# A change to a kernel

A Trainium2 kernel in raw Bass. Each change is traced through the code before it is run; then its result is given, and at the end why.

## The inputs

The reference program's inputs, by name, type and shape:

~~~text
x: float32 [6250, 128]
src: int32 [200000]
dst: int32 [200000]
edge_attr_3: float32 [200000, 3]
edge_type_50: int32 [200000]
edge_weight: float32 [200000]
L0_gnn_bases: float32 [4, 128, 128]
L0_gnn_comps: float32 [50, 4]
L0_gnn_alpha: float32 [50, 1]
L1_gnn_W_up0: float32 [32, 32]
L1_gnn_W_up1: float32 [32, 32]
L1_gnn_mlp_w0: float32 [8, 64]
L1_gnn_mlp_b0: float32 [64]
L1_gnn_mlp_w1: float32 [64, 64]
L1_gnn_mlp_b1: float32 [64]
L1_gnn_mlp_w2: float32 [64, 128]
L1_gnn_mlp_b2: float32 [128]
L1_gnn_W_out0: float32 [64, 32]
L1_gnn_W_out1: float32 [64, 32]
~~~

## The kernel

This version passes the check below. Parts that the changes do not touch are left out, as marked.

~~~python
import numpy as np
import concourse.bass as bass
import concourse.mybir as mybir
from contextlib import ExitStack
F32, BF16, I32 = mybir.dt.float32, mybir.dt.bfloat16, mybir.dt.int32
ALU = mybir.AluOpType
ACT = mybir.ActivationFunctionType
AXX = mybir.AxisListType.X
P = 128
D = 128
NODES = 6250
NT = -(-NODES // P) + 1
NPAD = NT * P
EDGES = 200000
TPS = 4
# ... lines 16 to 32 stand in the diff
MUL = 32
GSLOT = 4
GSLOT0 = 2
CHUNK = 16
NCH = TILES // CHUNK
EPS = 1e-5
DB = 5
SQ3 = 3.0 ** 0.5
def build(nc, a, out):
    ctx = ExitStack()
    with ctx:
        def sb(name, shape, dt=F32):
            return ctx.enter_context(nc.sbuf_tensor(name, shape, dt))
        def ps(name, shape, dt=F32):
            return ctx.enter_context(nc.psum_tensor(name, shape, dt))
        def sem(name):
            return ctx.enter_context(nc.semaphore(name))
        def dram(name, shape):
# ... lines 51 to 57 stand in the diff
        arena = sb("arena", [P, 12800])
        emb = arena
        rows_i = arena[:, 0:BLOCKS * 5 * P].bitcast(I32)
        src_rows = rows_i[:, 0:BLOCKS * P].rearrange("q (j e) -> q j e", j=BLOCKS)
        dst_rows = rows_i[:, BLOCKS * P:2 * BLOCKS * P].rearrange("q (j e) -> q j e", j=BLOCKS)
# ... lines 63 to 69 stand in the diff
        M0 = 2 * TPS * 2 * D
        hid0 = coef_mem[:, M0:M0 + 256]
# ... lines 72 to 84 left out
        wedge = gmem[:, 1024:2048].rearrange("p (s i x) -> p s i x", s=2, i=TPS)
        wsum = gmem[:, 2048:3072].rearrange("p (s x) -> p s x", s=2)
# ... lines 87 to 95 stand in the diff
        fold_in = arena[:, 0:2 * DB * 2 * D].rearrange("p (b t x) -> p b t x", b=2, t=DB)
        ulen, utmp = coef_mem[:, 0:COLS], coef_mem[:, COLS:2 * COLS]
        same = sb("same", [P, 2, TPS, P])
        zero = sb("zero", [P, 800])
        ident = sb("ident", [P, P])
        iota = sb("iota", [P, P])
# ... lines 102 to 110 stand in the diff
        flags = sb("flags", [1, 2], I32)
        st_edge = sb("st_edge", [P, RING, TPS, 6])
        gidx = sb("gidx", [P, RING, TPS], I32)
        sidx = sb("sidx", [P, TPS, TPS], I32)
# ... lines 115 to 125 left out
        ones = sb("ones", [P, P])
# ... lines 127 to 133 left out
        dinv = sb("dinv", [P, NT])
# ... lines 135 to 139 left out
        bank = [ps(f"bank{i}", [P, 512]) for i in range(8)]
# ... lines 141 to 143 left out
        zeroed = sem("zeroed")
# ... lines 145 to 149 left out
        hots, chunk_mm = sem("hots"), sem("chunk_mm")
        deg_mm, deg_row, deg_t = sem("deg_mm"), sem("deg_row"), sem("deg_t")
        vec_done, root_done = sem("vec_done"), sem("root_done")
        scale_done = sem("scale_done")
        wprep = sem("wprep")
        based, based_mm = sem("based"), sem("based_mm")
        ext_ok, ext_mm, viol_ok, viol_mm = sem("ext_ok"), sem("ext_mm"), sem("viol_ok"), sem("viol_mm")
        flag_ok = sem("flag_ok")
        typ_hots, coef_mm, coef_out = sem("typ_hots"), sem("coef_chunk_mm"), sem("coef_out")
        h_done, h_turned, hT_out, node_mm, node_ev = (sem(k) for k in ("h_done", "h_turned", "hT_out", "node_mm", "node_ev"))
# ... lines 160 to 168 stand in the diff
        pool_done = [sem("pool_done0"), sem("pool_done1")]
        st_out = sem("st_out")
        COUNTS = {
# ... lines 172 to 174 left out
            "f1": {"dve": "staged near_ok mids_ok", "pe": "h0_mm h1_mm w_mm summed", "act": "h0_ok h1_ok sum_ok", "pool": "let_go"},
            "g1": {"dve": "staged same_ok tmp_ok sidx_ok mids_ok", "pe": "spread ranked h0_mm h1_mm w_mm summed",
# ... lines 177 to 188 stand in the diff
                    eng.sem_inc(K[k][n], LEAD)
            for s in MORE[who]:
# ... lines 191 to 194 left out
        def steps(j, n):
            return j * RING + (n + LEAD)
        def hold(eng):
            eng.wait_ge(padded, 1)
# ... lines 199 to 209 left out
        def _(sp):
# ... lines 211 to 260 left out
            with sp.If(flag == 0):
# ... lines 262 to 264 left out
                    sp.wait_ge(F["summed"], steps(j, q - TPS + 1))
                    sp.dma_start(win[:, q % TPS, :], rows[bass.ds(node * NB, P), :]).then_inc(win_in[q % TPS], 16)
                def one_pass(j, loads):
                    for q in range(RING):
                        window(j, q)
                        if q % 4 == 3 and q // 4 < len(loads):
                            b = q // 4
                            sp.wait_ge(F["hot_ok"], steps(j, q + 1))
                            types(b, *loads[b])
                with sp.Fori(0, PASSES - 2) as j:
# ... lines 275 to 282 stand in the diff
                        sp.wait_ge(typ_hots, c * 2 + (b - 1 + LEAD))
                        types(b, c * (2 * TYPES) + b * TYPES)
                sp.wait_ge(typ_hots, NCH - 3 + LEAD)
# ... lines 286 to 310 stand in the diff
                sp.wait_ge(K["g1"]["w_mm"], STEPS + 1 + LEAD)
            sp.sem_inc(layer_done[1], 1)
            for k in range(NT // DB):
                if k >= 2:
                    sp.wait_ge(fold_c, (k - 1) * DB + LEAD)
                sp.dma_start(fold_in[:, k % 2, :, :], acc1[k * DB * P:(k + 1) * DB * P, :].rearrange("(t p) d -> p t d", p=P)).then_inc(ld_fold[k % 2], 16)
# ... lines 317 to 323 left out
        def _(pool):
            start(pool, "pool")
            IX = bass.IndirectOffsetOnAxis
            def gather(k, tab, gat, slots, j, s):
                pool.wait_ge(K[k]["staged"], steps(j, s + 1))
                pool.sem_inc(K[k]["let_go"], 1)
                for i in range(TPS):
                    pool.indirect_dma_start(gat[:, s % slots, i, :], None, tab, IX(ap=gidx[:, s % RING, i:i + 1], axis=0)).then_inc(got[k][s % slots], 16)
            def add_step(k, j, q):
                S = K[k]
# ... lines 334 to 345 stand in the diff
                        r = (NT - 1) * P + n * (P // LEAD)
                        pool.dma_start(acc[r:r + P // LEAD, 0:D], zero[0:P // LEAD, 0:D]).then_inc(s, 16)
# ... lines 348 to 352 left out
            with pool.Else():
                G = K["g0"]
# ... lines 355 to 362 left out
                        pool.wait_ge(G["summed"], steps(j, q))
# ... lines 364 to 370 left out
            with pool.If(flag == 0):
                F = K["f1"]
                prime("f1", [acc1])
                for s in range(GSLOT - 1):
                    gather("f1", xtab, gat1, GSLOT, 0, s)
                with pool.Fori(0, PASSES) as j:
# ... lines 377 to 388 stand in the diff
            with pool.Else():
                G = K["g1"]
# ... lines 391 to 393 left out
                with pool.Fori(0, PASSES) as j:
                    for q in range(RING):
                        pool.wait_ge(G["summed"], steps(j, q))
                        gather("g1", xtab, gat1, GSLOT, j, q + GSLOT - 1)
                        pool.wait_ge(G["sidx_ok"], steps(j, q + 1))
                        pool.wait_ge(G["sum_ok"], steps(j, q + 1))
                        for i in range(TPS):
                            pool.wait_ge(added["g1"][0], j * (16 * RING * TPS) + 16 * (q * TPS + i + LEAD))
                            pool.sem_inc(G["let_go"], 1)
                            pool.indirect_dma_start(acc1, IX(ap=sidx[:, q % TPS, i:i + 1], axis=0), sum_out[:, q % 2, i, :], None,
                                                    compute_op=ALU.add).then_inc(added["g1"][0], 16)
                        pool.wait_ge(added["g1"][0], j * (16 * RING * TPS) + 16 * ((q + 1) * TPS + LEAD))
                        pool.sem_inc(G["out_free"], 1)
# ... lines 407 to 410 left out
        def _(act):
            start(act, "act")
            C = nc.scalar.copy
# ... lines 414 to 426 left out
            def node_rows(base, w):
                def norm(n, b):
                    hold(act)
                    act.wait_ge(h_turned, n + (base - 1 + LEAD))
                    nc.scalar.activation(hrow[:, b, :], xn[:, bass.ds(n, 1), :].rearrange("p o d -> p (o d)"), ACT.Relu,
                                         bias=nbias[:, bass.ds(n, 1)], scale=rstd[:, bass.ds(n, 1)]).then_inc(h_done, 1)
# ... lines 433 to 454 left out
            with act.If(flag == 0):
                F = K["f0"]
                with act.Fori(0, PASSES) as j:
                    for q in range(RING):
                        act.wait_ge(F["m_mm"], steps(j, q + 1))
# ... lines 460 to 466 stand in the diff
                    for b in range(2):
                        hold(act)
                        act.wait_ge(coef_mm, c * 2 + (b + 1 + LEAD))
                        C(coef_mem[:, bass.ds(c * (2 * CHUNK * NB) + b * CHUNK * NB, CHUNK * NB)], bank[b][:, 0:CHUNK * NB]).then_inc(coef_out, 1)
                act.wait_ge(coef_out, NCH + LEAD)
                G = K["g0"]
                with act.Fori(0, PASSES) as j:
                    for q in range(RING):
                        hold(act)
                        act.wait_ge(got["g0"][q % GSLOT0], j * (16 * TPS * RING // GSLOT0) + 16 * TPS * (q // GSLOT0 + 1))
                        for i in range(TPS):
                            for b in range(NB):
                                g = gat0[:, q % GSLOT0, i, b * D:(b + 1) * D]
# ... lines 480 to 497 stand in the diff
                act.wait_ge(S["h1_mm"], steps(j, n))
# ... lines 499 to 519 stand in the diff
                        for h in range(2):
                            last = C(sum_out[:, q % 2, 2 * h:2 * h + 2, :], bank[h][:, :].rearrange("p (i x) -> p i x", i=2))
                        last.then_inc(G["sum_ok"], 1)
            with act.Fori(0, NT // 2) as t:
                for b in range(2):
                    act.wait_ge(fold_t, t * 2 + (b + 1 + LEAD))
# ... lines 526 to 528 left out
        def _(dve):
            start(dve, "dve")
            own = [0]
            def link(ins):
                own[0] += 1
                ins.then_inc(dve_own, 1)
                dve.wait_ge(dve_own, own[0])
# ... lines 536 to 545 left out
            V.memset(w_o[:, :, :], 0.0)
# ... lines 547 to 552 stand in the diff
            ids = BLOCKS * P
            dve.wait_ge(ld_src, 48)
            V.tensor_copy(arena[:, 0:ids], rows_i[:, 0:ids]).then_inc(rows_ok, 1)
            dve.wait_ge(ld_dst, 48)
            V.tensor_copy(arena[:, ids:2 * ids], rows_i[:, ids:2 * ids]).then_inc(rows_ok, 1)
# ... lines 558 to 591 left out
            V.tensor_scalar(dinv[:, :], bank[3][:, 0:NT], 1.0, None, ALU.max).then_inc(vec_done, 1)
# ... lines 593 to 595 left out
            link(V.tensor_tensor(dinv[:, :], dinv[:, :], dpos[:, :], ALU.mult))
            link(V.tensor_tensor(rstd[:, :], rstd[:, :], dinv[:, :], ALU.mult))
# ... lines 598 to 629 stand in the diff
            link(V.tensor_scalar(table[:, :], table[:, :], alpha[:, 0:1], None, ALU.mult))
# ... lines 631 to 659 left out
            def same_rows(k, j, q):
                S, L = K[k], int(k[1])
# ... lines 662 to 664 left out
            def scatter_rows(k, j, q):
                S, L = K[k], int(k[1])
                dve.wait_ge(S["sidx_ok"], steps(j, q))
                dve.wait_ge(S["ranked"], steps(j, q + 1))
                V.tensor_scalar(dupd[:, :], bank[3][:, TPS * (q % 2):TPS * (q % 2) + TPS], pcol[:, 2:3], pcol[:, 3:4], ALU.is_gt, ALU.mult).then_inc(S["tmp_ok"], 1)
                dve.wait_ge(S["tmp_ok"], steps(j, q + 1))
                V.tensor_tensor(sidx[:, q % TPS, :], dupd[:, :], st_edge[:, q % RING, :, L], ALU.max).then_inc(S["sidx_ok"], 1)
            def stage0(k, j, s, rows):
                c0 = j * (RING * TPS) + s * TPS
                last = V.tensor_copy(st_edge[:, s % RING, :, 0:2], edge[:, bass.ds(c0, TPS), 0:2])
                if rows:
                    last = V.tensor_copy(gidx[:, s % RING, :], edge[:, bass.ds(c0, TPS), 1])
# ... lines 677 to 689 stand in the diff
                m = mid[:, q % 2, :, :]
                mc = m[:, :, 2 * MUL:].rearrange("p i (c k) -> p i c k", c=3)
                unit = st_edge[:, q % RING, :, 2:5].unsqueeze(3).to_broadcast([P, TPS, 3, MUL])
                done = j * RING + (q + 1)
                dve.wait_ge(got[k][q % GSLOT], j * (16 * TPS * RING // GSLOT) + 16 * TPS * (q // GSLOT + 1))
                V.tensor_tensor(vdot[:, :, :, :], gv, unit, ALU.mult).then_inc(own[0], 1)
# ... lines 696 to 707 left out
            with dve.If(flag == 0):
                F = K["f0"]
                def hot(j, s):
# ... lines 711 to 713 left out
                    dve.wait_ge(F["coef_mm"], steps(j, s - 1))
# ... lines 715 to 721 stand in the diff
                    cf = bank[6 + s % 2][:, 0:TPS * NB].rearrange("p (i b) -> p i b", b=NB)
                    V.tensor_tensor(wedge[:, s % 2, :, :].rearrange("p i (n b) -> p i n b", b=NB),
                                    near[:, s % 2, :, :].unsqueeze(3).to_broadcast([P, TPS, WIN, NB]),
                                    cf.unsqueeze(2).to_broadcast([P, TPS, WIN, NB]), ALU.mult).then_inc(F["le_ok"], 1)
# ... lines 726 to 732 left out
                scatter_rows("f0", 0, 0)
# ... lines 734 to 746 stand in the diff
                with dve.Fori(0, NCH // 2) as c:
                    for b in range(2):
                        dve.wait_ge(ld_typ[b], c * 16 + 16)
                        dve.wait_ge(coef_mm, c * 2 + (b - 1 + LEAD))
                        V.tensor_scalar(typ_hot[:, b, :], typ[:, b, :], pcol[0:64, 0:1], None, ALU.is_equal).then_inc(typ_hots, 1)
                dve.wait_ge(coef_mm, NCH + LEAD)
# ... lines 753 to 756 left out
                with dve.Fori(0, PASSES) as j:
                    for q in range(RING):
                        hold(dve)
# ... lines 760 to 789 stand in the diff
            link(V.tensor_tensor(gap, gap, gap, ALU.mult))
# ... lines 791 to 806 stand in the diff
                    dve.wait_ge(F["staged"], steps(j, s + 1))
                    V.tensor_tensor(near1[:, s % 2, :, :], iota[:, 0:WIN].unsqueeze(1).to_broadcast([P, TPS, WIN]),
                                    st_edge[:, s % RING, :, 5:6].to_broadcast([P, TPS, WIN]), ALU.is_equal).then_inc(F["near_ok"], 1)
                for s in range(GSLOT):
                    stage1("f1", 0, s)
                near_rows1(0, 0)
# ... lines 813 to 827 stand in the diff
                G = K["g1"]
                for s in range(GSLOT):
                    stage1("g1", 0, s)
                same_rows("g1", 0, 0)
# ... lines 832 to 837 stand in the diff
                        same_rows("g1", j, q + 1)
                        mids("g1", j, q)
                        dve.wait_ge(G["out_free"], steps(j, q - 2))
# ... lines 841 to 848 left out
        def _(pe):
            start(pe, "pe")
            T = nc.tensor
# ... lines 852 to 870 left out
            with pe.Fori(0, NCH // 2) as c:
                for b in range(2):
                    pe.wait_ge(hots, c * 2 + (b + 1 + LEAD))
                    for i in range(CHUNK):
                        last = T.matmul(bank[2][0:NT, 0:P], hi_hot[:, b, i, :], lo_hot[:, b, i, :], start=False, stop=False)
                    last.then_inc(chunk_mm, 1)
# ... lines 877 to 888 stand in the diff
                    pe.wait_ge(hT_out, n + (base - 1 + LEAD))
                    T.transpose(bank[6 + b][:, 0:P], hrow[:, b, :], ident[:, :]).then_inc(h_turned, 1)
                def prod(n, b):
                    pe.wait_ge(hT_out, n + (base + 1 + LEAD))
                    pe.wait_ge(node_ev, n + (base - 1 + LEAD))
# ... lines 894 to 901 left out
                    prod(NT - 2 + b, b)
# ... lines 903 to 911 stand in the diff
                S, L = K[k], int(k[1])
                pe.wait_ge(S["staged"], steps(j, q + 1))
                pe.wait_ge(S["same_ok"], steps(j, q))
# ... lines 915 to 917 left out
            def rank(k, j, q):
                S = K[k]
# ... lines 920 to 927 left out
                    pe.wait_ge(F["hot_ok"], steps(j, q + 1))
# ... lines 929 to 949 left out
                        pe.wait_ge(F["sum_ok"], steps(j, q - 1))
# ... lines 951 to 953 left out
            with pe.Else():
                G = K["g0"]
# ... lines 956 to 965 left out
                with pe.Fori(0, PASSES) as j:
                    for q in range(RING):
# ... lines 968 to 970 left out
                        pe.wait_ge(G["sum_ok"], steps(j, q - 1))
                        for i in range(TPS):
                            for b in range(NB):
                                last = T.matmul(bank[q % 2][:, i * D:(i + 1) * D], same[:, q % 2, i, :], gat0[:, q % GSLOT0, i, b * D:(b + 1) * D],
                                                start=(b == 0), stop=(b == NB - 1))
# ... lines 976 to 984 stand in the diff
                T.matmul(bank[6][:, 256:512], w_m1[:, :], hid0, start=True, stop=True).then_inc(S["h1_mm"], 1)
            def mlp_out(k, j, q):
                S = K[k]
                pe.wait_ge(S["mids_ok"], steps(j, q - 1))
# ... lines 989 to 993 left out
                last.then_inc(S["w_mm"], 1)
            with pe.If(flag == 0):
                F = K["f1"]
                mlp("f1", 0, 0)
# ... lines 998 to 1013 stand in the diff
                G = K["g1"]
                spread("g1", 0, 0)
# ... lines 1016 to 1025 left out
                        pe.wait_ge(G["sum_ok"], steps(j, q))
# ... lines 1027 to 1056 left out
def constants():
    p = np.arange(P)
    pcol = np.zeros((P, 8), np.float32)
    pcol[:, 0] = p
    pcol[:, 1] = 2.0 ** (63 - p)
    pcol[:, 2] = 2.5 * 2.0 ** (63 - p)
# ... lines 1063 to 1069 stand in the diff
    from concourse.bass_utils import run_bass_kernel_spmd
    nc = bacc.Bacc("TRN2", target_bir_lowering=False, num_devices=1)
# ... lines 1072 to 1077 left out
~~~

## The check

Each version is built for the chip and then run in the instruction-level simulator with its race detector on. The run must end, and the outputs must be finite and agree with the reference within bounds. A version can fail by a data race, a semaphore race, a deadlock, NaN or inf, wrong values, a read of memory that it has not written, or a refusal by the build. The simulator fills memory that was never written with NaN and refuses most reads of bytes that still belong to an earlier tile.

## Change 1, to the kernel above

~~~diff
--- before.py
+++ after.py
@@ -16,17 +16,18 @@
 RING = 8
 GROUPS = 16
 TILES = 1568
-TPG = TILES // GROUPS
 PASSES = TILES // (TPS * RING)
 STEPS = TILES // TPS
 BLOCKS = 13
 COLS = BLOCKS * P
 WIN = P // 4
 LEAD = 4
-EPG = TPG * P
+QUARTER = STEPS // 4
+STEP_EDGES = TPS * P
+ACCS = 2 * TPS
+EARLY = 8
 PAD_NODE = NODES
 NB = 4
-EMB_PARTS = [(n * 3200, (n + 1) * 3200) for n in range(4)]
 NREL = 50
 CENTERS = 8
 HID = 64
@@ -51,7 +52,7 @@
             return nc.dram_tensor(name, shape, F32, kind="Internal").ap()
         ytab = dram("ytab", [NPAD, NB * D])
         xtab = dram("xtab", [NPAD, D])
-        acc0 = [dram(f"acc0_{i}", [NPAD, D]) for i in range(TPS)]
+        acc0 = [dram(f"acc0_{i}", [NPAD, D]) for i in range(ACCS)]
         acc1 = dram("acc1", [NPAD, 2 * D])
         xn = sb("xn", [P, NT, D])
         edge = sb("edge", [P, COLS, 6])
@@ -63,7 +64,7 @@
         attr_rows = arena[:, 2 * BLOCKS * P:5 * BLOCKS * P].rearrange("q (j e) -> q j e", j=BLOCKS)
         TY0 = BLOCKS * 5 * P
         typ = arena[0:64, TY0:TY0 + 2 * CHUNK * P].bitcast(I32).rearrange("q (b e) -> q b e", b=2)
-        accin = arena[:, 0:2 * TPS * DB * D].rearrange("p (b r x) -> p b r x", b=2, r=TPS)
+        accin = arena[:, 0:2 * ACCS * DB * D].rearrange("p (b r x) -> p b r x", b=2, r=ACCS)
         coef_mem = sb("coef_mem", [P, COLS * NB])
         coef = coef_mem[:, :].rearrange("p (t b) -> p t b", b=NB)
         mid = coef_mem[:, 0:2 * TPS * 2 * D].rearrange("p (s i x) -> p s i x", s=2, i=TPS)
@@ -87,9 +88,9 @@
         win = gmem[:, 3072:3584].rearrange("p (s x) -> p s x", s=TPS)
         near = gmem[:, 3584:3840].rearrange("p (s i x) -> p s i x", s=2, i=TPS)
         near1 = coef_mem[:, M0 + 1408:M0 + 1664].rearrange("p (s i x) -> p s i x", s=2, i=TPS)
-        wbase1 = coef_mem[:, 0:TILES // 2]
-        wbase0 = coef_mem[:, 1024:1024 + STEPS]
-        emb_tmp = coef_mem[:, 0:3200]
+        wbase = coef_mem[:, 0:STEPS]
+        wgap = coef_mem[:, 512:512 + STEPS - QUARTER]
+        above = coef_mem[:, M0 + 1664:M0 + 1920]
         node_out = gmem[:, 0:2 * 512].rearrange("p (b x) -> p b x", b=2)
         sum_out = sb("sum_out", [P, 2, TPS, 2 * D])
         sum_out0 = sum_out[:, :, :, :].rearrange("p s i x -> p (s i x)").rearrange("p (s i x) -> p s i x", s=TPS, i=TPS)
@@ -102,9 +103,8 @@
         pcol = sb("pcol", [P, 8])
         lo_f = sum_out[:, :, :, :].rearrange("p s i x -> p (s i x)")[:, 0:COLS]
         hi_f = sb("hi_f", [P, COLS])
-        local0 = hi_f
         base_row = sb("base_row", [1, 400], I32)
-        fidx_all = sb("fidx_all", [P, STEPS // 2])
+        fidx_all = sb("fidx_all", [P, QUARTER])
         fidx = sb("fidx", [P, 4], I32)
         ext = sb("ext", [P, 8])
         ext_t = sb("ext_t", [8, 2])
@@ -160,9 +160,9 @@
         st_tab = [sem("st_tab0"), sem("st_tab1")]
         ld_acc = [sem("ld_acc0"), sem("ld_acc1")]
         acc_used, x_done = sem("acc_used"), sem("x_done")
-        blk = [sem(f"blk{n}") for n in range(4)]
+        blk = [sem(f"blk{n}") for n in range(5)]
         layer_in = sem("layer_in")
-        emb_ld, emb_v, emb_a = sem("emb_ld"), sem("emb_v"), sem("emb_a")
+        emb_ld, emb_ld2, emb_b, emb_v, emb_a, emb_ok = (sem(k) for k in ("emb_ld", "emb_ld2", "emb_b", "emb_v", "emb_a", "emb_ok"))
         ld_fold = [sem("ld_fold0"), sem("ld_fold1")]
         fold_t, fold_c, fold_mm = sem("fold_t"), sem("fold_c"), sem("fold_mm")
         layer_done = [sem("layer_done0"), sem("layer_done1")]
@@ -177,12 +177,13 @@
                    "act": "h0_ok h1_ok sum_ok", "pool": "out_free let_go"},
         }
         K = {k: {n: sem(f"{n}_{k}") for names in v.values() for n in names.split()} for k, v in COUNTS.items()}
-        added = {k: [sem(f"added{i}_{k}") for i in range(TPS if k in ("f0", "g0") else 1)] for k in K}
+        added0, added1 = [sem(f"added0_{i}") for i in range(ACCS)], [sem("added1")]
+        added = {"f0": added0, "g0": added0, "f1": added1, "g1": added1}
         got = {k: [sem(f"got{i}_{k}") for i in range(GSLOT0 if k == "g0" else GSLOT)] for k in ("g0", "f1", "g1")}
         win_in = [sem(f"win_in{i}") for i in range(TPS)]
-        mids_own = {k: [sem(f"mids_own{n}_{k}") for n in range(4)] for k in ("f1", "g1")}
-        MORE = {"pe": [chunk_mm, node_mm, h_turned, fold_t, fold_mm, coef_mm], "act": [hT_out, node_ev, coef_out, fold_c],
-                "dve": [x_done, acc_used, hots, typ_hots], "pool": [], "sp": []}
+        mids_own = [sem(f"mids_own{n}") for n in range(4)]
+        MORE = {"pe": [chunk_mm, node_mm, h_turned, fold_t, fold_mm, coef_mm], "act": [hT_out, node_ev, coef_out, fold_c, emb_a, emb_ok],
+                "dve": [x_done, acc_used, hots, typ_hots, emb_b, emb_v], "pool": [], "sp": []}
         def start(eng, who):
             for k, v in COUNTS.items():
                 for n in v.get(who, "").split():
@@ -275,8 +276,9 @@
                     one_pass(j, [(j * (2 * TYPES) + 2 * TYPES, TYPES), (j * (2 * TYPES) + 3 * TYPES, TYPES)])
                 one_pass(PASSES - 2, [((NCH - 2) * TYPES, TYPES), ((NCH - 1) * TYPES, LASTTYPES)])
                 one_pass(PASSES - 1, [(0, TYPES)])
-                for i in range(TPS):
-                    sp.wait_ge(added["f0"][i], 16 * (STEPS + LEAD))
+                sp.wait_ge(F["hot_ok"], STEPS + 2 + LEAD)
+                for i in range(ACCS):
+                    sp.wait_ge(added["f0"][i], 16 * (STEPS // 2 + LEAD))
             with sp.Else():
                 with sp.Fori(1, NCH // 2 - 1) as c:
                     for b in range(2):
@@ -286,25 +288,39 @@
                 types(0, (NCH - 2) * TYPES)
                 sp.wait_ge(typ_hots, NCH - 2 + LEAD)
                 types(1, (NCH - 1) * TYPES, LASTTYPES)
-                for i in range(TPS):
-                    sp.wait_ge(added["g0"][i], 16 * (STEPS + LEAD))
+                sp.wait_ge(typ_hots, NCH + LEAD)
+                for i in range(ACCS):
+                    sp.wait_ge(added["g0"][i], 16 * (STEPS // 2 + LEAD))
             sp.sem_inc(layer_done[0], 1)
             def bring(k, b):
-                for r in range(TPS):
+                for r in range(ACCS):
                     sp.dma_start(accin[:, b, r, :].rearrange("p (t d) -> p t d", t=DB),
                                  acc0[r][bass.ds(k * (DB * P), DB * P), :].rearrange("(t p) d -> p t d", p=P)).then_inc(ld_acc[b], 16)
             with sp.Fori(0, NT // DB // 2) as k:
                 for b in range(2):
                     sp.wait_ge(acc_used, k * 2 + (b - 1 + LEAD))
                     bring(k * 2 + b, b)
+            def emb_rows(c, m):
+                r = 2 * CENTERS * (m // 2 * 4 + c) + CENTERS * (m % 2)
+                return slice(r, r + CENTERS)
+            def weights(p0, p1, done):
+                for g in range(GROUPS):
+                    c, m = g // 4, g % 4
+                    e0, n = c * QUARTER * STEP_EDGES, min(p1, PASSES - (c == 3))
+                    w = a["edge_weight"][e0 + p0 * 1024:e0 + n * 1024].rearrange("(j m e) -> m j e", m=4, e=256)
+                    sp.dma_start(emb[emb_rows(c, m), p0 * 256:n * 256].rearrange("p (j e) -> p j e", e=256),
+                                 w[m:m + 1].to_broadcast([CENTERS, n - p0, 256])).then_inc(done, 16)
+            sp.wait_ge(acc_used, NT // DB + LEAD)
+            weights(0, EARLY, emb_ld)
             tables(xtab, D, NT)
-            sp.wait_ge(emb_v, 1)
-            for g in range(GROUPS):
-                n = min(EPG, EDGES - g * EPG)
-                sp.dma_start(emb[CENTERS * g:CENTERS * (g + 1), 0:n],
-                             a["edge_weight"].rearrange("(o e) -> o e", o=1)[:, g * EPG:g * EPG + n].to_broadcast([CENTERS, n])).then_inc(emb_ld, 16)
+            weights(EARLY, PASSES, emb_ld2)
+            for m in range(2):
+                e0 = EDGES // 1024 * 1024 + m * 256
+                n = min(256, EDGES - e0)
+                sp.dma_start(emb[emb_rows(3, m), (PASSES - 1) * 256:(PASSES - 1) * 256 + n],
+                             a["edge_weight"].rearrange("(o e) -> o e", o=1)[:, e0:e0 + n].to_broadcast([CENTERS, n])).then_inc(emb_ld2, 16)
             with sp.If(flag == 0):
-                sp.wait_ge(added["f1"][0], 16 * (STEPS // 2 + LEAD))
+                sp.wait_ge(added["f1"][0], 16 * (QUARTER + LEAD))
                 sp.wait_ge(K["f1"]["w_mm"], STEPS + 1 + LEAD)
             with sp.Else():
                 sp.wait_ge(added["g1"][0], 16 * (TILES + LEAD))
@@ -334,12 +350,13 @@
                 pool.wait_ge(S["sidx_ok"], steps(j, q + 1))
                 pool.wait_ge(S["sum_ok"], steps(j, q + 1))
                 for i in range(TPS):
-                    pool.wait_ge(added[k][i], j * (16 * RING) + 16 * (q + LEAD))
+                    n = q % 2 * TPS + i
+                    pool.wait_ge(added[k][n], j * (16 * RING // 2) + 16 * (q // 2 + LEAD))
                     pool.sem_inc(S["out_free" if i == TPS - 1 else "let_go"], 1)
-                    pool.indirect_dma_start(acc0[i], IX(ap=sidx[:, q % TPS, i:i + 1], axis=0),
-                                            sum_out0[:, q % TPS, i, :], None, compute_op=ALU.add).then_inc(added[k][i], 16)
+                    pool.indirect_dma_start(acc0[n], IX(ap=sidx[:, q % TPS, i:i + 1], axis=0),
+                                            sum_out0[:, q % TPS, i, :], None, compute_op=ALU.add).then_inc(added[k][n], 16)
             flag = window_flag(pool)
-            pool.wait_ge(zeroed, 16 * (TPS + 1))
+            pool.wait_ge(zeroed, 16 * (ACCS + 1))
             def prime(k, accs):
                 for acc, s in zip(accs, added[k]):
                     for n in range(LEAD):
@@ -377,12 +394,12 @@
                     for q in range(RING):
                         pool.wait_ge(F["mids_ok"], steps(j, q))
                         gather("f1", xtab, gat1, GSLOT, j, q + GSLOT - 1)
-                        if q % 2:
-                            h = q // 2
-                            pool.wait_ge(F["sum_ok"], j * (RING // 2) + (h + 1 + LEAD))
-                            pool.wait_ge(added["f1"][0], j * (16 * RING // 2) + 16 * (h + LEAD))
+                        if q % 4 == 3:
+                            h = q // 4
+                            pool.wait_ge(F["sum_ok"], j * 2 + (h + 1 + LEAD))
+                            pool.wait_ge(added["f1"][0], j * 32 + 16 * (h + LEAD))
                             pool.sem_inc(F["let_go"], 1)
-                            pool.indirect_dma_start(acc1, IX(ap=fidx[:, h:h + 1], axis=0), sum_out[:, h % 2, 0, :], None,
+                            pool.indirect_dma_start(acc1, IX(ap=fidx[:, h:h + 1], axis=0), sum_out[:, h, 0, :], None,
                                                     compute_op=ALU.add).then_inc(added["f1"][0], 16)
                 for n in range(GSLOT):
                     pool.wait_ge(got["f1"][n], 16 * TPS * (STEPS // GSLOT + (n < GSLOT - 1)))
@@ -460,7 +477,7 @@
                         act.wait_ge(F["summed"], steps(j, q - 1))
                         C(wsum[:, q % 2, :], bank[4 + q % 2][:, :]).then_inc(F["m_ok"], 1)
                         act.wait_ge(F["summed"], steps(j, q + 1))
-                        act.wait_ge(F["out_free"], steps(j, q - 2))
+                        act.wait_ge(F["out_free"], steps(j, q - 1))
                         C(sum_out0[:, q % TPS, :, :], bank[q % 2][:, :].rearrange("p (i x) -> p i x", i=TPS)).then_inc(F["sum_ok"], 1)
             with act.Else():
                 with act.Fori(0, NCH // 2) as c:
@@ -480,18 +497,20 @@
                                 last = nc.scalar.mul(g, g, coef_mem[:, bass.ds(j * (RING * TPS * NB) + (q * TPS + i) * NB + b, 1)])
                         last.then_inc(G["scaled"], 1)
                         act.wait_ge(G["summed"], steps(j, q + 1))
-                        act.wait_ge(G["out_free"], steps(j, q - 2))
+                        act.wait_ge(G["out_free"], steps(j, q - 1))
                         C(sum_out0[:, q % TPS, :, :], bank[q % 2][:, :].rearrange("p (i x) -> p i x", i=TPS)).then_inc(G["sum_ok"], 1)
             act.wait_ge(pool_done[0], 1)
             roots(rstd[:, :], 4)
             act.wait_ge(scale_done, 2)
             node_rows(NT, D)
-            for n, (lo, hi) in enumerate(EMB_PARTS):
-                act.wait_ge(emb_v, 2 + n)
-                nc.scalar.activation(emb[:, lo:hi], emb[:, lo:hi], ACT.Square, bias=pcol[:, 4:5], scale=float(CENTERS - 1)).then_inc(emb_a, 1)
-            for n, (lo, hi) in enumerate(EMB_PARTS):
-                act.wait_ge(emb_a, n + 1)
-                nc.scalar.activation(emb[:, lo:hi], emb[:, lo:hi], ACT.Exp, scale=-0.5).then_inc(emb_a, 1)
+            def radial(p):
+                w = emb[:, bass.ds(p * 256, 256)]
+                hold(act)
+                act.wait_ge(emb_v, p + (1 + LEAD))
+                nc.scalar.activation(w, w, ACT.Square, bias=pcol[:, 4:5], scale=float(CENTERS - 1)).then_inc(emb_a, 1)
+                hold(act)
+                act.wait_ge(emb_a, p + (1 + LEAD))
+                nc.scalar.activation(w, w, ACT.Exp, scale=-0.5).then_inc(emb_ok, 1)
             def mlp(S, j, n):
                 act.wait_ge(S["h0_mm"], steps(j, n))
                 nc.scalar.activation(hid0, bank[6][:, 0:256], ACT.Silu, bias=b_m[:, 0:1]).then_inc(S["h0_ok"], 1)
@@ -499,21 +518,27 @@
                 nc.scalar.activation(hid1, bank[6][:, 256:512], ACT.Silu, bias=b_m[:, 1:2]).then_inc(S["h1_ok"], 1)
             with act.If(flag == 0):
                 F = K["f1"]
+                radial(0)
                 mlp(F, 0, 1)
                 act.wait_ge(added["f1"][0], 16 * LEAD)
                 with act.Fori(0, PASSES) as j:
                     for q in range(RING):
+                        if q == 4:
+                            radial(j + 1)
                         mlp(F, j, q + 2)
-                        if q % 2:
-                            h = q // 2
+                        if q % 4 == 3:
+                            h = q // 4
                             act.wait_ge(F["summed"], steps(j, q + 1))
-                            act.wait_ge(added["f1"][0], j * (16 * RING // 2) + 16 * (h - 1 + LEAD))
-                            C(sum_out[:, h % 2, 0, :], bank[h % 2][:, 0:2 * D]).then_inc(F["sum_ok"], 1)
+                            act.wait_ge(added["f1"][0], j * 32 + 16 * (h - 1 + LEAD))
+                            C(sum_out[:, h, 0, :], bank[h][:, 0:2 * D]).then_inc(F["sum_ok"], 1)
             with act.Else():
                 G = K["g1"]
+                radial(0)
                 mlp(G, 0, 1)
                 with act.Fori(0, PASSES) as j:
                     for q in range(RING):
+                        if q == 4:
+                            radial(j + 1)
                         mlp(G, j, q + 2)
                         act.wait_ge(G["summed"], steps(j, q + 1))
                         act.wait_ge(G["out_free"], steps(j, q - 1))
@@ -547,6 +572,7 @@
             V.memset(table[:, :], 0.0)
             V.memset(alpha[:, :], 0.0)
             V.memset(edge[:, :, 5], 0.0)
+            V.memset(emb[:, (PASSES - 1) * 256:], 0.0)
             V.memset(zero[:, :], 0.0)
             V.memset(zero_b[:, :], 0.0)
             V.memset(ones[:, :], 1.0).then_inc(padded, 1)
@@ -598,32 +624,22 @@
             V.scalar_tensor_tensor(nbias[:, :], mean, -1.0, rstd[:, :], ALU.mult, ALU.mult).then_inc(scale_done, 1)
             dve.wait_ge(turned_out, 20)
             dve.wait_ge(based_mm, 1)
-            V.tensor_copy(wbase0, bank[0][:, 0:STEPS])
-            for h in range(2):
-                last = V.tensor_copy(wbase1[:, h * TPG * 4:(h + 1) * TPG * 4], bank[1 + h][:, 0:TPG * 4])
-            link(V.tensor_copy(base_row[0:1, 0:STEPS], bank[0][0:1, 0:STEPS]))
-            V.memset(local0[:, TILES:COLS], 0.0)
-            V.tensor_tensor(local0[:, 0:TILES].rearrange("p (s i) -> p s i", i=TPS), edge[:, 0:TILES, 1].rearrange("p (s i) -> p s i", i=TPS),
-                            wbase0.unsqueeze(2).to_broadcast([P, STEPS, TPS]), ALU.subtract)
-            l1 = edge[:, 0:TILES, 5].rearrange("p (s i) -> p s i", i=2)
-            V.tensor_tensor(l1, edge[:, 0:TILES, 1].rearrange("p (s i) -> p s i", i=2),
-                            wbase1.unsqueeze(2).to_broadcast([P, TILES // 2, 2]), ALU.subtract)
-            by = wbase1.rearrange("p (h c j) -> p c j h", h=RING // 2, c=4)
+            link(V.tensor_copy(wbase, bank[0][:, 0:STEPS]))
+            V.tensor_copy(base_row[0:1, 0:STEPS], bank[0][0:1, 0:STEPS])
+            link(V.tensor_tensor(edge[:, 0:TILES, 5].rearrange("p (s i) -> p s i", i=TPS), edge[:, 0:TILES, 1].rearrange("p (s i) -> p s i", i=TPS),
+                                 wbase.unsqueeze(2).to_broadcast([P, STEPS, TPS]), ALU.subtract))
             for c in range(4):
                 r = slice(WIN * c, WIN * (c + 1))
-                V.tensor_scalar(fidx_all[r, :].rearrange("p (j h) -> p j h", h=RING // 2), by[r, c], pcol[r, 5:6], None, ALU.add)
-            link(V.tensor_tensor(lo_f[:, 0:(GROUPS - 1) * PASSES], wbase1[:, PASSES:], wbase1[:, 0:(GROUPS - 1) * PASSES], ALU.subtract))
+                V.tensor_scalar(fidx_all[r, :], wbase[r, c * QUARTER:(c + 1) * QUARTER], pcol[r, 5:6], None, ALU.add)
+            link(V.tensor_tensor(wgap, wbase[:, QUARTER:], wbase[:, 0:STEPS - QUARTER], ALU.subtract))
             MX, MN = ALU.max, ALU.min
-            V.tensor_reduce(ext[:, 0:1], local0[:, 0:TILES], AXX, MX)
-            V.tensor_reduce(ext[:, 1:2], local0[:, 0:TILES], AXX, MN)
-            V.tensor_reduce(ext[:, 2:3], edge[:, 0:TILES, 5], AXX, MX)
-            V.tensor_reduce(ext[:, 3:4], edge[:, 0:TILES, 5], AXX, MN)
-            link(V.tensor_reduce(ext[:, 4:5], lo_f[:, 0:(GROUPS - 1) * PASSES], AXX, MN))
-            link(V.tensor_scalar(ext[:, 1:2], ext[:, 1:2], -1.0, None, ALU.mult))
-            V.tensor_scalar(ext[:, 3:5], ext[:, 3:5], -1.0, None, ALU.mult).then_inc(ext_ok, 1)
+            V.tensor_reduce(ext[:, 0:1], edge[:, 0:TILES, 5], AXX, MX)
+            V.tensor_reduce(ext[:, 1:2], edge[:, 0:TILES, 5], AXX, MN)
+            link(V.tensor_reduce(ext[:, 2:3], wgap, AXX, MN))
+            V.tensor_scalar(ext[:, 1:3], ext[:, 1:3], -1.0, None, ALU.mult).then_inc(ext_ok, 1)
             dve.wait_ge(ext_mm, 1)
-            link(V.tensor_reduce(ext_t[0:5, 0:1], bank[0][0:5, 0:P], AXX, MX))
-            V.tensor_scalar(ext_t[0:5, 1:2], ext_t[0:5, 0:1], pcol[0:5, 6:7], None, ALU.is_gt).then_inc(viol_ok, 1)
+            link(V.tensor_reduce(ext_t[0:3, 0:1], bank[0][0:3, 0:P], AXX, MX))
+            V.tensor_scalar(ext_t[0:3, 1:2], ext_t[0:3, 0:1], pcol[0:3, 6:7], None, ALU.is_gt).then_inc(viol_ok, 1)
             dve.wait_ge(viol_mm, 1)
             V.tensor_copy(flags[0:1, 0:1], bank[1][0:1, 0:1]).then_inc(flag_ok, 1)
             dve.wait_ge(ld_w, 16 * 19)
@@ -677,13 +693,12 @@
                 last.then_inc(K[k]["staged"], 1)
             def stage1(k, j, s):
                 q = s % RING
-                for g in range(2):
-                    c0 = (j + s // RING) * 2 + (2 * q + g) * TPG
-                    V.tensor_copy(st_edge[:, q, 2 * g:2 * g + 2, :], edge[:, bass.ds(c0, 2), :])
-                    last = V.tensor_copy(gidx[:, q, 2 * g:2 * g + 2], edge[:, bass.ds(c0, 2), 0])
+                c0 = (j + s // RING) * (2 * TPS) + (q % 4 * QUARTER + q // 4) * TPS
+                V.tensor_copy(st_edge[:, q, :, :], edge[:, bass.ds(c0, TPS), :])
+                last = V.tensor_copy(gidx[:, q, :], edge[:, bass.ds(c0, TPS), 0])
                 last.then_inc(K[k]["staged"], 1)
             def mids(k, j, q):
-                S, own = K[k], mids_own[k]
+                S, own = K[k], mids_own
                 w = bank[4 + q % 2][:, :].rearrange("p (i x) -> p i x", i=TPS)
                 g = gat1[:, q % GSLOT, :, :]
                 gv = g[:, :, MUL:].rearrange("p i (c k) -> p i c k", c=3)
@@ -715,7 +730,7 @@
                     V.tensor_scalar(thot[:, s % 2, :], typ[:, b, (s % 4) * TPS * P:(s % 4 + 1) * TPS * P], pcol[0:64, 0:1], None, ALU.is_equal).then_inc(F["hot_ok"], 1)
                 def near_rows(j, s):
                     V.tensor_tensor(near[:, s % 2, :, :], iota[:, 0:WIN].unsqueeze(1).to_broadcast([P, TPS, WIN]),
-                                    local0[:, bass.ds(j * (RING * TPS) + s * TPS, TPS)].unsqueeze(2).to_broadcast([P, TPS, WIN]), ALU.is_equal).then_inc(F["near_ok"], 1)
+                                    edge[:, bass.ds(j * (RING * TPS) + s * TPS, TPS), 5:6].to_broadcast([P, TPS, WIN]), ALU.is_equal).then_inc(F["near_ok"], 1)
                 def edge_weights(j, s):
                     dve.wait_ge(F["near_ok"], steps(j, s + 1))
                     dve.wait_ge(F["coef_mm"], steps(j, s + 1))
@@ -734,13 +749,14 @@
                 with dve.Fori(0, PASSES) as j:
                     for q in range(RING):
                         hold(dve)
-                        dve.wait_ge(F["summed"], steps(j, q))
+                        dve.wait_ge(F["m_mm"], steps(j, q))
+                        dve.wait_ge(F["ranked"], steps(j, q))
                         stage0("f0", j, q + 3, False)
                         hot(j, q + 2)
                         near_rows(j, q + 1)
                         same_rows("f0", j, q + 1)
                         edge_weights(j, q + 1)
-                        dve.wait_ge(F["out_free"], steps(j, q - 1))
+                        dve.wait_ge(F["out_free"], steps(j, q))
                         scatter_rows("f0", j, q + 1)
             with dve.Else():
                 G = K["g0"]
@@ -760,30 +776,28 @@
                         dve.wait_ge(G["summed"], steps(j, q))
                         stage0("g0", j, q + GSLOT0, True)
                         same_rows("g0", j, q + 1)
-                        dve.wait_ge(G["out_free"], steps(j, q - 1))
+                        dve.wait_ge(G["out_free"], steps(j, q))
                         scatter_rows("g0", j, q + 1)
             dve.wait_ge(layer_done[0], 1)
             with dve.Fori(0, NT // DB // 2) as k:
                 for b in range(2):
                     kk = k * 2 + b
-                    dve.wait_ge(ld_acc[b], k * (16 * TPS) + 16 * TPS)
+                    dve.wait_ge(ld_acc[b], k * (16 * ACCS) + 16 * ACCS)
                     w = accin[:, b, :, :]
-                    V.tensor_tensor(w[:, 0, :], w[:, 0, :], w[:, 1, :], ALU.add)
-                    V.tensor_tensor(w[:, 2, :], w[:, 2, :], w[:, 3, :], ALU.add).then_inc(blk[0], 1)
-                    dve.wait_ge(blk[0], kk + 1)
-                    V.tensor_tensor(w[:, 0, :], w[:, 0, :], w[:, 2, :], ALU.add).then_inc(blk[1], 1)
-                    dve.wait_ge(blk[1], kk + 1)
+                    for n, half in enumerate((4, 2, 1)):
+                        V.tensor_tensor(w[:, 0:half, :], w[:, 0:half, :], w[:, half:2 * half, :], ALU.add).then_inc(blk[n], 1)
+                        dve.wait_ge(blk[n], kk + 1)
                     w3 = w[:, 0, :].rearrange("p (t d) -> p t d", t=DB)
-                    V.tensor_tensor(w3, w3, dinv[:, bass.ds(kk * DB, DB)].unsqueeze(2).to_broadcast([P, DB, D]), ALU.mult).then_inc(blk[2], 1)
-                    dve.wait_ge(blk[2], kk + 1)
+                    V.tensor_tensor(w3, w3, dinv[:, bass.ds(kk * DB, DB)].unsqueeze(2).to_broadcast([P, DB, D]), ALU.mult).then_inc(blk[3], 1)
+                    dve.wait_ge(blk[3], kk + 1)
                     xb = xn[:, bass.ds(kk * DB, DB), :]
                     V.tensor_tensor(xb, xb, w3, ALU.add).then_inc(acc_used, 1)
                     dve.wait_ge(acc_used, kk + (1 + LEAD))
                     for t in range(DB):
                         last = V.bn_stats(stats[:, bass.ds(kk * DB + t, 1), :].rearrange("p o s -> p (o s)"),
                                           xn[:, bass.ds(kk * DB + t, 1), :].rearrange("p o d -> p (o d)"))
-                    last.then_inc(blk[3], 1)
-            dve.wait_ge(blk[3], NT // DB)
+                    last.then_inc(blk[4], 1)
+            dve.wait_ge(blk[4], NT // DB)
             V.tensor_tensor(mean, stats[:, :, 1], stats[:, :, 4], ALU.add)
             V.tensor_tensor(var, stats[:, :, 2], stats[:, :, 5], ALU.add)
             link(V.tensor_tensor(gap, stats[:, :, 1], stats[:, :, 4], ALU.subtract))
@@ -791,16 +805,19 @@
             V.tensor_scalar(mean, mean, 0.5, None, ALU.mult)
             link(V.scalar_tensor_tensor(var, gap, D / 4.0, var, ALU.mult, ALU.add))
             V.tensor_scalar(rstd[:, :], var, 1.0 / D, EPS, ALU.mult, ALU.add).then_inc(vec_done, 1)
-            V.memset(emb[:, :], 0.0).then_inc(emb_v, 1)
             dve.wait_ge(root_done, 4)
             link(V.reciprocal(rstd[:, :], rstd[:, :]))
             V.scalar_tensor_tensor(nbias[:, :], mean, -1.0, rstd[:, :], ALU.mult, ALU.mult).then_inc(scale_done, 1)
+            def bounded(p):
+                w = emb[:, bass.ds(p * 256, 256)]
+                V.tensor_scalar(above, w, 1.0, 1e9, ALU.is_gt, ALU.mult)
+                hold(dve)
+                V.tensor_scalar(w, w, 0.0, 1.0, ALU.max, ALU.min).then_inc(emb_b, 1)
+                hold(dve)
+                dve.wait_ge(emb_b, p + (1 + LEAD))
+                V.tensor_tensor(w, w, above, ALU.add).then_inc(emb_v, 1)
             dve.wait_ge(emb_ld, 16 * GROUPS)
-            for n, (lo, hi) in enumerate(EMB_PARTS):
-                link(V.tensor_scalar(emb_tmp[:, 0:hi - lo], emb[:, lo:hi], 1.0, 1e9, ALU.is_gt, ALU.mult))
-                link(V.tensor_scalar(emb[:, lo:hi], emb[:, lo:hi], 0.0, 1.0, ALU.max, ALU.min))
-                V.tensor_tensor(emb[:, lo:hi], emb[:, lo:hi], emb_tmp[:, 0:hi - lo], ALU.add).then_inc(emb_v, 1)
-                dve.wait_ge(emb_v, n + 2)
+            bounded(0)
             with dve.If(flag == 0):
                 F = K["f1"]
                 def near_rows1(j, s):
@@ -813,15 +830,18 @@
                 dve.wait_ge(added["f1"][0], 16 * LEAD)
                 with dve.Fori(0, PASSES) as j:
                     for q in range(RING):
+                        if q == 2:
+                            dve.wait_ge(emb_ld2, 16 * (GROUPS + 2))
+                            bounded(j + 1)
                         hold(dve)
                         dve.wait_ge(F["summed"], steps(j, q))
                         dve.wait_ge(F["mids_ok"], steps(j, q))
                         stage1("f1", j, q + GSLOT)
-                        if q % 2 == 0:
-                            h = q // 2
+                        if q % 4 == 0:
+                            h = q // 4
                             hold(dve)
-                            dve.wait_ge(added["f1"][0], j * (16 * RING // 2) + 16 * (h - 3 + LEAD))
-                            V.tensor_copy(fidx[:, h:h + 1], fidx_all[:, bass.ds(j * (RING // 2) + h, 1)])
+                            dve.wait_ge(added["f1"][0], j * 32 + 16 * (h - 1 + LEAD))
+                            V.tensor_copy(fidx[:, h:h + 1], fidx_all[:, bass.ds(j * 2 + h, 1)])
                         near_rows1(j, q + 1)
                         mids("f1", j, q)
             with dve.Else():
@@ -832,6 +852,9 @@
                 scatter_rows("g1", 0, 0)
                 with dve.Fori(0, PASSES) as j:
                     for q in range(RING):
+                        if q == 2:
+                            dve.wait_ge(emb_ld2, 16 * (GROUPS + 2))
+                            bounded(j + 1)
                         hold(dve)
                         dve.wait_ge(G["summed"], steps(j, q))
                         stage1("g1", j, q + GSLOT)
@@ -877,12 +900,7 @@
             T.matmul(bank[2][0:NT, 0:P], zero_b[:, 0:NT], zero_b[:, :], start=False, stop=True).then_inc(deg_mm, 1)
             pe.wait_ge(deg_row, 1)
             T.transpose(bank[3][:, 0:NT], deg[:, :], ident[0:NT, 0:NT]).then_inc(deg_t, 1)
-            half = GROUPS * PASSES // 2
-            T.matmul(bank[0][:, 0:STEPS], ones[0:1, :], edge[0:1, 0:TILES:TPS, 1], start=True, stop=True)
-            T.matmul(bank[1][:, 0:half], ones[0:1, :], edge[0:1, 0:TILES // 2:2, 1], start=True, stop=True)
-            pe.wait_ge(deg_mm, 1)
-            pe.wait_ge(scale_done, 1)
-            T.matmul(bank[2][:, 0:half], ones[0:1, :], edge[0:1, TILES // 2:TILES:2, 1], start=True, stop=True).then_inc(based_mm, 1)
+            T.matmul(bank[0][:, 0:STEPS], ones[0:1, :], edge[0:1, 0:TILES:TPS, 1], start=True, stop=True).then_inc(based_mm, 1)
             def node_product(base, weights, w, extra=None):
                 def turn(n, b):
                     pe.wait_ge(h_done, n + (base + 1))
@@ -903,9 +921,9 @@
             pe.wait_ge(ld_w, 16 * 19)
             node_product(0, bases[:, :, :].rearrange("p b d -> p (b d)"), NB * D)
             pe.wait_ge(ext_ok, 1)
-            T.transpose(bank[0][0:5, 0:P], ext[:, 0:5], ident[:, :]).then_inc(ext_mm, 1)
+            T.transpose(bank[0][0:3, 0:P], ext[:, 0:3], ident[:, :]).then_inc(ext_mm, 1)
             pe.wait_ge(viol_ok, 1)
-            T.matmul(bank[1][0:1, 0:1], ext_t[0:5, 1:2], ones[0:5, 0:1], start=True, stop=True).then_inc(viol_mm, 1)
+            T.matmul(bank[1][0:1, 0:1], ext_t[0:3, 1:2], ones[0:3, 0:1], start=True, stop=True).then_inc(viol_mm, 1)
             flag = window_flag(pe)
             pe.wait_ge(layer_in, 1)
             def spread(k, j, q):
@@ -976,9 +994,10 @@
                         last.then_inc(G["summed"], 1)
             pe.wait_ge(wprep, 1)
             node_product(NT, w_up[:, :], D)
-            pe.wait_ge(emb_a, 2 * len(EMB_PARTS))
             def mlp(k, j, q):
                 S = K[k]
+                if q % RING == 0:
+                    pe.wait_ge(emb_ok, j + (q // RING + 1 + LEAD))
                 pe.wait_ge(S["h1_ok"], steps(j, q))
                 T.matmul(bank[6][:, 0:256], w_m0[:, q % RING, :], emb[:, bass.ds((j + q // RING) * 256, 256)], start=True, stop=True).then_inc(S["h0_mm"], 1)
                 pe.wait_ge(S["h0_ok"], steps(j, q + 1))
@@ -998,16 +1017,15 @@
                 mlp_out("f1", 0, 0)
                 with pe.Fori(0, PASSES) as j:
                     for q in range(RING):
-                        h = q // 2
+                        h, c = q // 4, q % 4
                         mlp("f1", j, q + 1)
                         pe.wait_ge(F["near_ok"], steps(j, q + 1))
-                        if q % 2 == 0:
-                            pe.wait_ge(F["sum_ok"], j * (RING // 2) + (h - 1 + LEAD))
+                        if c == 0:
+                            pe.wait_ge(F["sum_ok"], j * 2 + (h - 1 + LEAD))
                         pe.wait_ge(F["mids_ok"], steps(j, q + 1))
                         for i in range(TPS):
-                            c = 2 * (q % 2) + i // 2
-                            last = T.matmul(bank[h % 2][WIN * c:WIN * (c + 1), 0:2 * D], near1[:, q % 2, i, :], mid[:, q % 2, i, :],
-                                            start=(i % 2 == 0), stop=(i % 2 == 1))
+                            last = T.matmul(bank[h][WIN * c:WIN * (c + 1), 0:2 * D], near1[:, q % 2, i, :], mid[:, q % 2, i, :],
+                                            start=(i == 0), stop=(i == TPS - 1))
                         last.then_inc(F["summed"], 1)
                         mlp_out("f1", j, q + 1)
             with pe.Else():
@@ -1063,7 +1081,7 @@
     pcol[:, 3] = (NT - 1) * P + p
     pcol[:, 4] = -(p % CENTERS)
     pcol[:, 5] = p % WIN
-    pcol[0:5, 6] = [WIN - 1, 0, WIN - 1, 0, -WIN]
+    pcol[0:3, 6] = [WIN - 1, 0, -WIN]
     return {"c_ident": np.eye(P, dtype=np.float32), "c_iota": np.tile(p.astype(np.float32), (P, 1)), "c_pcol": pcol}
 def kernel(**inputs):
     import concourse.bacc as bacc
~~~

### Trace

1. Hunks in order:
   - Constants: QUARTER = 392/4 = 98, ACCS = 8, EARLY = 8.
   - `acc0` becomes eight DRAM tables.
   - `accin` becomes 2·8·5·128 = 10240 columns of `arena`.
   - `wbase`, `wgap` and `above` lie in `coef_mem`. `local0` goes, and `fidx_all` is 98 wide.
   - Semaphores: `blk` has five, `emb_ld2`, `emb_b` and `emb_ok` are new, `added0`/`added1` and `mids_own` are shared between branches.
   - sp: new waits, `bring` over 8, weights in two batches.
   - pool: `add_step` alternates two sets of four tables; f1 adds every fourth step.
   - act: `out_free` waits move, `radial(p)` per pass.
   - dve: tail memset, one window base, new f0 waits, add tree, `bounded(p)`, new `stage1` order.
   - pe: one base matmul, `emb_ok` waits, f1 sums over four steps in bank[h].
   - `pcol` has three bounds.

2. Scatter counts, layer 0. Table n = q%2·4+i is used four times a pass. `j * (16 * RING // 2) + 16 * (q // 2 + LEAD)` equals 16·(4j + q//2 + 4), all earlier adds on that table plus the four primes. The final sp wait 16·(196+4) equals 49·4 adds plus primes. f0 and g0 are exclusive branches, so the shared list is incremented by one.

3. Is slot reuse still covered with two adds in flight? The `out_free` increment of step t now follows waits for the adds of step t-2. ACT at step q overwrites `sum_out0[q%4]`, last used at q-4; it waits for count q-1, the increment of step q-2, which proves q-4 landed. DVE writes `sidx` for q+1, last used at q-3; count q is the increment of step q-1, which proves q-3. Both moved waits are exact.

4. Does that stall? DVE at q needs pool step q-1, hence `sum_ok` q and `summed` q. The old code already needed `summed` q at the top of that trip, and ACT then needs only `out_free` q-2. No cycle shows.

5. f0 DVE drops `summed` for `m_mm` and `ranked` at count q. Trip q overwrites `same[(q+1)%2]` and `wedge[(q+1)%2]`, used by step q-1. The matmul bodies are left out, but the two counts name the product and rank of step q-1. `near` is written and read in the printed DVE code. Bank 3: rank q+2 plausibly needs `same_ok` q+2, issued on DVE after `scatter_rows` q+1 has read; that wait is left out. `hot` keeps its wait on `coef_mm`.

6. `near_rows` now reads `edge[..., 5:6]`. At j=48, q=7 it reaches tiles 1568..1571 of 1664; column 5 was set by `V.memset(edge[:, :, 5], 0.0)`.

7. Base setup. `link` covers wbase before its readers, column 5 before the reductions, and wgap before its minimum; `ext[:, 2:3]` is linked before the scaling. Three columns agree with `[WIN - 1, 0, -WIN]`. The dropped PE waits guarded the bank 2 matmul, which is gone; the bank 0 matmul stood before them already. The bank 0 transpose waits for `ext_ok`, after DVE's reads.

8. Does the layer 1 order agree with the weights? `stage1` takes tile (c·98 + 2j + q//4)·4 with c = q%4. `emb_rows(c, m)` puts m in partitions 16·(4·(m//2)+c)+8·(m%2), thus step q = c+4·(m//2), half m%2. Its edges start at c·50176 + p·1024 + m·256, the same step 2p+m//2. `fidx_all` column 2j+h takes quarter c in quadrant c. These match.

9. Last quarter: 3·50176 + 48·1024 = 199680 = `EDGES // 1024 * 1024`; the two remainders are 256 and 64 edges. Bytes never loaded lie in columns 12288..12543. `V.memset(emb[:, (PASSES - 1) * 256:], 0.0)` covers them, and also pass 49 (12544..12799), which the last `bounded(j + 1)` and `mlp` read. `typ` later overwrites 12288..12415 of partitions 0..63, so partitions 56..63 keep small integers at columns 12352..12415. As floats these are tiny, finite and belong to padding.

10. Can that memset race with the first load of `typ[:, 1]` (10368..12415)? One side is `V.memset`, before `padded`. The first `types` calls are among omitted sp lines, so their waits are unseen. This stays open.

11. Overwrites by weight DMAs: sp waits `acc_used` at 10+4, the last reader of `accin`. Old type reads are closed by `hot_ok` at STEPS+2+LEAD (two prologue steps plus 392 trips) and `typ_hots` at NCH+LEAD. Later `fold_in` covers columns 0..2559; in f1 sp waits `w_mm` at STEPS+1 first.

12. `bounded(p)`: `above` is written, then `w` increments `emb_b`, then the add waits p+1+LEAD. Does that cover `above`, one instruction earlier? VectorE is strict FIFO by the Trainium skill on TensorE queue depths, and the waited instruction stands between producer and consumer; the skill's VectorE page says one intervening op or the semaphore removes the stale read. Whether omitted lines 72 to 84 use `M0 + 1664` onward is not visible.

13. `radial`: `emb_v`, `emb_a`, `emb_ok` all wait at p+1+LEAD, and their LEADs come from `MORE`. PE asks for `emb_ok` j+2+LEAD at q+1=8; ACT supplies it at q=4 and DVE at q=2. DVE's trip 2 needs ACT products of early steps only, so the pipeline advances.

14. f1 sums. N = 2j+h. PE at c=0 waits N-1+LEAD copies, thus bank[h]'s N-2 copy is done. ACT waits 16·(N-1+LEAD) adds before reusing `sum_out[:, h]`, and DVE the same for `fidx`. Each c owns a 32-partition quadrant; by the Trainium skill's PSUM page `start` clears bits only over the quadrants written, so four groups in one bank survive. ACT copies after `summed` of the fourth. The final count 98+4 matches.

15. Add tree: halves 4, 2, 1 with `blk[0..2]` at kk+1, then `blk[3]` and `blk[4]`; `ld_acc` expects 16·8 per block. The pool's `zeroed` 16·9 needs one zeroing DMA per table, in omitted lines.

16. Forecast: every printed count closes. The riskiest new access is the tail memset against the first `typ` load, with its ordering unseen; the tail's initialisation itself is closed by that memset. A pass is the likelier result, a data race at that spot the main alternative.

Verdict before the run: it passes the check (chance of passing: 72 in 100).

### Result

The version passed the check.

## Why change 1 passed

A near version failed with a semaphore race:

~~~text
SemaphoreRace: SP (I-786) increments semaphore 151:emb_ld from 256 to 272 and is not ordered after DVE (I-4878)'s wait for it >= 256, which can be met by SP (I-741) (incremented it to 16), SP (I-742) (incremented it to 32), SP (I-743) (incremented it to 48), SP (I-744) (incremented it to 64), SP (I-745) (incremented it to 80), SP (I-746) (incremented it to 96), SP (I-747) (incremented it to 112), SP (I-748) (incremented it to 128), SP (I-749) (incremented it to 144), SP (I-750) (incremented it to 160), SP (I-751) (incremented it to 176), SP (I-752) (incremented it to 192), SP (I-753) (incremented it to 208), SP (I-754) (incremented it to 224), SP (I-755) (incremented it to 240), SP (I-756) ( [cut]
~~~

From that version to this one (the hunks that bear on the fault; one other is left out):

~~~diff
--- before.py
+++ after.py
@@ -163,5 +163,5 @@
         blk = [sem(f"blk{n}") for n in range(5)]
         layer_in = sem("layer_in")
-        emb_ld, emb_b, emb_v, emb_a, emb_ok = (sem(k) for k in ("emb_ld", "emb_b", "emb_v", "emb_a", "emb_ok"))
+        emb_ld, emb_ld2, emb_b, emb_v, emb_a, emb_ok = (sem(k) for k in ("emb_ld", "emb_ld2", "emb_b", "emb_v", "emb_a", "emb_ok"))
         ld_fold = [sem("ld_fold0"), sem("ld_fold1")]
         fold_t, fold_c, fold_mm = sem("fold_t"), sem("fold_c"), sem("fold_mm")
@@ -301,21 +301,23 @@
                     sp.wait_ge(acc_used, k * 2 + (b - 1 + LEAD))
                     bring(k * 2 + b, b)
-            def weights(p0, p1):
+            def emb_rows(c, m):
+                r = 2 * CENTERS * (m // 2 * 4 + c) + CENTERS * (m % 2)
+                return slice(r, r + CENTERS)
+            def weights(p0, p1, done):
                 for g in range(GROUPS):
                     c, m = g // 4, g % 4
                     e0, n = c * QUARTER * STEP_EDGES, min(p1, PASSES - (c == 3))
                     w = a["edge_weight"][e0 + p0 * 1024:e0 + n * 1024].rearrange("(j m e) -> m j e", m=4, e=256)
-                    sp.dma_start(emb[CENTERS * g:CENTERS * (g + 1), p0 * 256:n * 256].rearrange("p (j e) -> p j e", e=256),
-                                 w[m:m + 1].to_broadcast([CENTERS, n - p0, 256])).then_inc(emb_ld, 16)
+                    sp.dma_start(emb[emb_rows(c, m), p0 * 256:n * 256].rearrange("p (j e) -> p j e", e=256),
+                                 w[m:m + 1].to_broadcast([CENTERS, n - p0, 256])).then_inc(done, 16)
             sp.wait_ge(acc_used, NT // DB + LEAD)
-            weights(0, EARLY)
+            weights(0, EARLY, emb_ld)
             tables(xtab, D, NT)
-            weights(EARLY, PASSES)
+            weights(EARLY, PASSES, emb_ld2)
             for m in range(2):
                 e0 = EDGES // 1024 * 1024 + m * 256
                 n = min(256, EDGES - e0)
-                r = CENTERS * (12 + m)
-                sp.dma_start(emb[r:r + CENTERS, (PASSES - 1) * 256:(PASSES - 1) * 256 + n],
-                             a["edge_weight"].rearrange("(o e) -> o e", o=1)[:, e0:e0 + n].to_broadcast([CENTERS, n])).then_inc(emb_ld, 16)
+                sp.dma_start(emb[emb_rows(3, m), (PASSES - 1) * 256:(PASSES - 1) * 256 + n],
+                             a["edge_weight"].rearrange("(o e) -> o e", o=1)[:, e0:e0 + n].to_broadcast([CENTERS, n])).then_inc(emb_ld2, 16)
             with sp.If(flag == 0):
                 sp.wait_ge(added["f1"][0], 16 * (QUARTER + LEAD))
@@ -829,5 +832,5 @@
                     for q in range(RING):
                         if q == 2:
-                            dve.wait_ge(emb_ld, 16 * (2 * GROUPS + 2))
+                            dve.wait_ge(emb_ld2, 16 * (GROUPS + 2))
                             bounded(j + 1)
                         hold(dve)
@@ -851,5 +854,5 @@
                     for q in range(RING):
                         if q == 2:
-                            dve.wait_ge(emb_ld, 16 * (2 * GROUPS + 2))
+                            dve.wait_ge(emb_ld2, 16 * (GROUPS + 2))
                             bounded(j + 1)
                         hold(dve)
~~~

The easiest break is the split weight load. `bounded(0)` needs only pass 0, which lies in the first batch of eight passes, so DVE runs `dve.wait_ge(emb_ld, 16 * GROUPS)`, which is 256, while SP later loads the rest.

Here `weights(0, EARLY, emb_ld)` issues 16 DMAs of 16 each, so `emb_ld` ends at exactly 256 and only the whole batch can meet the wait. The second batch and the two remainder DMAs count on `emb_ld2`: 16·(16+2) = 288, the value in `dve.wait_ge(emb_ld2, 16 * (GROUPS + 2))`, and nothing increments it afterwards.

The near version put both batches on `emb_ld`. Its message shows I-786 taking it from 256 to 272 without being ordered after DVE's wait (I-4878) for 256. It is the seventeenth increment of 16, after the sixteen of the first batch, so I-786 is the first DMA of `weights(EARLY, PASSES)`. The same diff also moves the rows with `emb_rows`, which bears on values and not on this semaphore. No printed SP wait between the batches shows that DVE has passed its wait or that the first batch has landed; the body of `tables` is left out.

The deciding rule comes from the message: where DMAs raise one semaphore, a later DMA's increment that an earlier wait on it did not count must be ordered after that wait or after the increments that the wait counted. The Trainium skill's DMA page gives the related chip hazard: DMAs in flight that share one semaphore can fill a count early. Whether the batches could overlap so on a chip is not run.

The trace in hindsight. Yet none decided the split load: step 1 notes "weights in two batches", step 11 treats only overwrites, and no step counts `emb_ld` to 256 or `emb_ld2` to 288. The pass was forecast without closing the fault that the near version had.

In the simulator the result settles step 10's doubt: the tail memset and the first `typ` load raised no race. It also settles step 12's doubt about `M0 + 1664`, as far as the check sees.

Step 5 rested on left-out matmul bodies and a "plausibly" for bank 3; step 10 on the omitted first `types` calls; step 15's zeroing count on left-out lines. Recounts hold: 98+4 adds in f1, 196+4 per layer 0 table, 199680 as the tail start.

To carry over. When a load is split into batches with a wait between, check that no later DMA increments the semaphore of the earlier wait unless it is ordered after that wait or after the increments that the wait counted, and recount each semaphore's final value.
